# A change to a kernel

A Trainium2 kernel in raw Bass. Each change is traced through the code before it is run; then its result is given, and at the end why.

## The inputs

From the reference program:

~~~python
kernel_name = 'mk_adj_resnorm_d2_adj_r2_864c64'
~~~

The reference program's inputs, by name, type and shape:

~~~text
x: float32 [16, 512, 128]
adj: float32 [16, 512, 512]
L1_gnn_w_se: float32 [3, 128]
L1_gnn_b_se: float32 [3]
L1_gnn_conv1_w: float32 [128, 128, 1]
L1_gnn_bn1_g: float32 [128]
L1_gnn_bn1_b: float32 [128]
L1_gnn_bn1_m: float32 [128]
L1_gnn_bn1_v: float32 [128]
L1_gnn_conv2_w: float32 [128, 128, 17]
L1_gnn_bn2_g: float32 [128]
L1_gnn_bn2_b: float32 [128]
L1_gnn_bn2_m: float32 [128]
L1_gnn_bn2_v: float32 [128]
L1_gnn_w_msg: float32 [128, 128]
L1_gnn_b_msg: float32 [128]
L1_gnn_w_ih: float32 [384, 256]
L1_gnn_b_ih: float32 [384]
L1_gnn_w_hh: float32 [384, 128]
L1_gnn_b_hh: float32 [384]
~~~

## The kernel

This version passes the check below. Parts that the changes do not touch are left out, as marked.

~~~python
from contextlib import ExitStack
import numpy as np
import concourse.bass as bass
from concourse import mybir
F32 = mybir.dt.float32
F32R = mybir.dt.float32r
ALU = mybir.AluOpType
ACT = mybir.ActivationFunctionType
AX = mybir.AxisListType
B, N, D = 16, 512, 128
T = N // 128
SE = 3
TAPS = 17
PAD = TAPS // 2
HT = (TAPS + 1) // 2
HALF = N // 2
HW = HALF + PAD
EPS = 1e-5
MIN_NORM = 1e-15
MAX_NORM = 1.0 - 0.004
ARTANH_MAX = float(np.float32(1 - 1e-07))
SERIES_BELOW = 0.25
SERIES = [1.0 / (2 * k + 1) for k in range(8)]
(V_G1, V_B1, V_M1, V_V1, V_G2, V_B2, V_M2, V_V2, V_IR, V_IZ, V_IN, V_HR, V_HZ, V_HN, V_SE) = range(15)
N_VEC = 15
(C_MU, C_NU, C_AA, C_BA, C_CA, C_AB, C_BB, C_CB) = range(8)
(W_SC1, W_BI1, W_SC2, W_BI2, W_HR, W_HZ, W_N, W_HHN, W_NU, W_T1, W_T2, W_T3, W_T4) = range(13)
# ... lines 28 to 42 left out
def build(nc, x, adj_t, w_conv2, w_gru, w_small, vectors, b_msg, rows_const, ident_in, out):
    with ExitStack() as ctx:
        def sem(name):
            return ctx.enter_context(nc.semaphore(name))
        def sb(name, shape, dt=F32, where=ctx):
            return where.enter_context(nc.sbuf_tensor(name, shape, dt))
        def psum(name):
            return ctx.enter_context(nc.psum_tensor(name, [128, 512], F32))
        bank_a = [psum("bank_a0"), psum("bank_a1")]
        bank_c = psum("bank_c")
        bank_p = psum("bank_p")
        bank_x = psum("bank_x")
        bank_y = psum("bank_y")
# ... lines 56 to 58 left out
        adj_hi = sb("adj_hi", [128, T, N], F32R)
        adj_lo = sb("adj_lo", [128, T, N], F32R)
        conv_hi = sb("conv_hi", [128, 3, HT, 128], F32R)
        conv_lo = sb("conv_lo", [128, 3, HT, 128], F32R)
        gru_hi = sb("gru_hi", [128, 9, 128], F32R)
        gru_lo = sb("gru_lo", [128, 9, 128], F32R)
        small_hi = sb("small_hi", [128, 3, 128], F32R)
        small_lo = sb("small_lo", [128, 3, 128], F32R)
        ident = sb("ident", [128, 128])
        vec = sb("vec", [128, N_VEC])
# ... lines 69 to 75 stand in the diff
        xt = sb("xt", [128, T, 128])
        xt_hi = sb("xt_hi", [128, T, 128], F32R)
        xt_lo = sb("xt_lo", [128, T, 128], F32R)
        supp = sb("supp", [128, N])
        supp_sq = sb("supp_sq", [128, T, 128])
        ss = sb("ss", [128, T])
        norm0 = sb("norm0", [128, T])
# ... lines 83 to 86 left out
        y1 = sb("y1", [128, T, 128])
        st1 = sb("st1", [128, T, 6])
        mv1 = sb("mv1", [128, 3, T])
        ve1 = sb("ve1", [128, T])
# ... lines 91 to 94 left out
        x1t_lo = [sb(f"x1t_lo{i}", [128, N], F32R) for i in range(2)]
        h = sb("h", [128, 3, HW])
# ... lines 97 to 111 stand in the diff
        am_lo = sb("am_lo", [128, T, N], F32R)
        msg = sb("msg", [128, T, 128])
# ... lines 114 to 124 left out
        xc_hi = sb("xc_hi", [128, N], F32R)
        xc_lo = sb("xc_lo", [128, N], F32R)
# ... lines 127 to 135 left out
        y2 = sb("y2", [128, T, 128])
        st2 = sb("st2", [128, T, 6])
        mv2 = sb("mv2", [128, 3, T])
# ... lines 139 to 157 stand in the diff
        xr_dram = x.rearrange("b (t p) d -> b p t d", p=128)
        adj_dram = adj_t.rearrange("b (t p) i -> b p t i", p=128)
        out_dram = out.rearrange("b (t p) d -> b p t d", p=128)
        def row_of(dram, b):
            return dram[b] if isinstance(b, int) else dram[bass.ds(b, 1)].rearrange("a p t d -> (a p) t d")
        def cast_r(ap):
            return ap
# ... lines 165 to 199 stand in the diff
                store(n - 3, 0)
                load(n + 1, 0)
                store(n - 2, 1)
            load(B - 1, 1)
            for b in range(B - 4, B):
                store(b, b % 2)
            for par in range(2):
# ... lines 207 to 223 stand in the diff
                pool.tensor_tensor(xt[:], x_rows[par][:], a_all, ALU.mult).then_inc(S["xt_done"], 1)
                pool.tensor_tensor(xt_hi[:], x_rows[par][:], a_all, ALU.mult).then_inc(S["xt_hi_done"], 1)
                pool.wait_ge(S["xt_done"], n + 1)
                pool.wait_ge(S["xt_hi_done"], n + 1)
                pool.tensor_tensor(xt_lo[:], xt[:], xt_hi[:].bitcast(F32), ALU.subtract).then_inc(S["xt_lo_done"], 1)
            def adj_low(n, par):
                for t in range(T):
                    pool.wait_ge(S["adj_hi_done"], at(n, T, t + 1))
                    pool.tensor_tensor(adj_lo[:, t, :], adj_sb[par][:, t, :], adj_hi[:, t, :].bitcast(F32),
# ... lines 233 to 239 stand in the diff
                pool.wait_ge(S["nn_done"], t + 1)
                pool.tensor_tensor(xd[:], x1t[par][:], nn[:], ALU.subtract).then_inc(S["xd_done"], 1)
# ... lines 242 to 277 stand in the diff
                    act.wait_ge(S["supp_mm"], n)
                for t in range(T):
# ... lines 280 to 286 stand in the diff
                    act.activation(supp_sq[:, t, :], bank_x[:, t * 128:(t + 1) * 128], ACT.Square,
                                   accum_out=ss[:, t:t + 1]).then_inc(S["ss_done"], 1)
            def front_tanh(n):
                act.wait_ge(S["norm_done"], n + 1)
                act.activation(th[:], norm[:], ACT.Tanh).then_inc(S["th_done"], 1)
            def front_x1t(n, par):
                act.wait_ge(S["x1t_mm"], n + 1)
                act.activation(x1t_hi[par][:], bank_x[:], ACT.Copy)
                act.activation(x1t[par][:], bank_x[:], ACT.Copy).then_inc(S["x1t_out"], 1)
                act.activation(x1_bias[:], bank_x[:], ACT.Identity, bias=der[:, W_BI2:W_BI2 + 1]
                               ).then_inc(S["x1t_out"], 1)
# ... lines 298 to 329 left out
            def main_exp(b, t):
                act.wait_ge(S["dist_mm"], at(b, T, t + 1))
                act.activation(e[:, t, :], bank_a[t % 2][:], ACT.Exp, scale=2.0).then_inc(S["exp_done"], 1)
            def main_amhi(b, t):
                act.wait_ge(S["am_done"], at(b, T, t + 1))
                act.activation(am_hi[:, t, :], e[:, t, :], ACT.Copy).then_inc(S["amhi_done"], 1)
            def main_conv_hi(b):
                act.wait_ge(S["cv_done"], b + 1)
                act.activation(xc_hi[:], cv[:], ACT.Relu).then_inc(S["xc_hi_done"], 1)
# ... lines 339 to 386 stand in the diff
            def small(ins):
                steps[0] += 1
                ins.then_inc(S["small_step"], 1)
                dve.wait_ge(S["small_step"], steps[0])
            for buf in (h, h_hi, h_lo):
# ... lines 392 to 460 stand in the diff
                dve.wait_ge(S["norm_done"], n + 1)
                dve.reciprocal(rnorm[:], norm[:]).then_inc(S["rnorm_done"], 1)
                dve.wait_ge(S["rnorm_done"], n + 1)
                dve.wait_ge(S["th_done"], n + 1)
                dve.scalar_tensor_tensor(fac[:], th[:], MAX_NORM, rnorm[:], ALU.min, ALU.mult).then_inc(S["fac_done"], 1)
            def front_y1(n, par):
                dve.wait_ge(S["fac_done"], n + 1)
                for t in range(T):
                    dve.scalar_tensor_tensor(y1[:, t, :], bank_x[:, t * 128:(t + 1) * 128], fac[:, t:t + 1],
                                             x_rows[par][:, t, :], ALU.mult, ALU.add).then_inc(S["y1_done"], 1)
            def stats(y, st, mv, ve, b, y_sem, y_per, st_sem, mv_sem, ve_sem):
# ... lines 472 to 484 left out
            def front_x1(n, par):
                if not (isinstance(n, int) and n < 2):
                    dve.wait_ge(S["y2_done"], n - 1)
                dve.wait_ge(S["pow_v1"], n + 1)
                for t in range(T):
                    dve.tensor_scalar(x1_rows[par][:, t, :], y1[:, t, :], mv1[:, 0, t:t + 1], rstd1[:, t:t + 1],
                                      ALU.subtract, ALU.mult).then_inc(S["x1_done"], 1)
# ... lines 492 to 501 left out
                dve.tensor_tensor(un[:], bank_p[:], un[:], ALU.add).then_inc(S["npre_done"], 1)
            def tail_o(t):
                dve.wait_ge(S["xd_done"], t + 1)
                dve.wait_ge(S["tz_done"], t + 1)
                dve.scalar_tensor_tensor(xd[:], tz[:], 1.0, xd[:], ALU.add, ALU.mult).then_inc(S["gate_done"], 1)
                dve.wait_ge(S["gate_done"], t + 1)
                dve.scalar_tensor_tensor(o[:], xd[:], 0.5, nn[:], ALU.mult, ALU.add).then_inc(S["o_done"], 1)
            def tail_y2(t, par):
                dve.wait_ge(S["out_mm"], t + 1)
                dve.tensor_tensor(y2[:], bank_w[:].rearrange("p (t d) -> p t d", t=T), x1_rows[par][:], ALU.add
# ... lines 512 to 524 stand in the diff
                dve.wait_ge(S["hhi_done"], b + 1)
                dve.tensor_tensor(h_lo[:, 0:2, :], h[:, 0:2, :], h_hi[:, 0:2, :].bitcast(F32), ALU.subtract
                                  ).then_inc(S["hlo_done"], 1)
                dve.tensor_tensor(h[:, 2, :], h[:, 0, :], h[:, 1, :], ALU.add).then_inc(S["hsum_done"], 1)
# ... lines 529 to 531 left out
                dve.tensor_tensor(h_lo[:, 2, :], h[:, 2, :], h_hi[:, 2, :].bitcast(F32), ALU.subtract
                                  ).then_inc(S["slo_done"], 1)
            def main_q(b):
                dve.wait_ge(S["smix_done"], b + 1)
                dve.scalar_tensor_tensor(q[:], bank_y[:], vec[:, V_SE:V_SE + 1], s_mix[:], ALU.add, ALU.mult
                                         ).then_inc(S["q_done"], 1)
                dve.wait_ge(S["q_done"], b + 1)
                dve.tensor_copy(q_hi[:], q[:]).then_inc(S["qhi_done"], 1)
            def main_dab(b):
                dve.wait_ge(S["qhi_done"], b + 1)
                dve.wait_ge(S["tatb_done"], at(b, 2, 2))
                dve.scalar_tensor_tensor(da[:], q_hi[:].bitcast(F32), rows[:, C_CA:C_CA + 1], ta[:], ALU.mult, ALU.add
                                         ).then_inc(S["da_done"], 1)
# ... lines 545 to 550 stand in the diff
            def main_msglo(b):
                dve.wait_ge(S["msg_hi_done"], b + 1)
                dve.scalar_tensor_tensor(msg_lo[:], msg[:], 0.0, msg_hi[:].bitcast(F32), ALU.max, ALU.subtract
                                         ).then_inc(S["msglo_done"], 1)
            def main_am(b, par, t):
                dve.wait_ge(S["exp_done"], at(b, T, t + 1))
                dve.tensor_tensor(e[:, t, :], e[:, t, :], adj_sb[par][:, t, :], ALU.mult).then_inc(S["am_done"], 1)
            def main_amlo(b, t):
                dve.wait_ge(S["amhi_done"], at(b, T, t + 1))
                dve.tensor_tensor(am_lo[:, t, :], e[:, t, :], am_hi[:, t, :].bitcast(F32), ALU.subtract
                                  ).then_inc(S["amlo_done"], 1)
            def main_conv(b):
# ... lines 563 to 566 left out
                for g in range(2):
                    ins = dve.scalar_tensor_tensor(zv[:, g, :], bank_p[:, 0:HALF], der[:, W_SC2:W_SC2 + 1],
# ... lines 569 to 571 left out
                dve.scalar_tensor_tensor(cv[:].rearrange("p (m g) -> p g m", g=2),
                                         bank_c[:].rearrange("p (g m) -> p g m", g=2), der[:, W_SC2:W_SC2 + 1],
                                         zv, ALU.mult, ALU.add).then_inc(S["cv_done"], 1)
            def main_conv_lo(b):
                dve.wait_ge(S["xc_hi_done"], b + 1)
                dve.scalar_tensor_tensor(xc_lo[:], cv[:], 0.0, xc_hi[:].bitcast(F32), ALU.max, ALU.subtract
                                         ).then_inc(S["xc_lo_done"], 1)
# ... lines 579 to 585 stand in the diff
                main_h(b)
                main_q(b)
                main_msgv(b)
                main_dab(b)
# ... lines 590 to 637 stand in the diff
                pe.matmul(out_ap, w_hi, v_hi, start=start, stop=False)
                pe.matmul(out_ap, w_lo, v_hi, start=False, stop=False)
                return pe.matmul(out_ap, w_hi, v_lo, start=False, stop=stop)
            def front_support(n):
# ... lines 642 to 648 stand in the diff
                pe.wait_ge(S["supp_out"], n + 1)
                for t in range(T):
                    last = pe.transpose(bank_x[:, t * 128:(t + 1) * 128], supp[:, t * 128:(t + 1) * 128], ident[:])
                last.then_inc(S["srow_mm"], 1)
            def front_x1t(n, par):
                for t in range(T):
                    pe.wait_ge(S["x1_done"], at(n, T, t + 1))
                    last = pe.transpose(bank_x[:, t * 128:(t + 1) * 128], x1_rows[par][:, t, :], ident[:])
                last.then_inc(S["x1t_mm"], 1)
            def tail_rows(t):
                pe.wait_ge(S["o_done"], t + 1)
                for k in range(T):
                    last = pe.transpose(bank_w[:, k * 128:(k + 1) * 128], o[:, k * 128:(k + 1) * 128], ident[:])
                last.then_inc(S["out_mm"], 1)
            def conv_part(b, p, which):
# ... lines 664 to 667 left out
                for s in range(HT):
                    last = pe.matmul(out_ap, w[:, p, s, :], v[:, sig, s:s + HALF],
                                     start=which == 0 and s == 0, stop=which == 2 and s == HT - 1)
                return last
            def dist(b, t):
                pe.matmul(bank_a[t % 2][:], da[:, t * 128:(t + 1) * 128], db[:], start=True, stop=True
# ... lines 674 to 680 stand in the diff
                pe.wait_ge(S["x1t_lo_done"], b + 1)
                passes(bank_x[:], small_hi[:, 0, :], small_lo[:, 0, :], xh[:], xl[:]).then_inc(S["conv1_done"], 1)
# ... lines 683 to 689 stand in the diff
                    pe.wait_ge(S["msgv_done"], b)
                for k in range(T):
# ... lines 692 to 761 stand in the diff
    import concourse.bacc as _bacc
# ... lines 763 to 793 left out
~~~

## The check

Each version is built for the chip and then run in the instruction-level simulator with its race detector on. The run must end, and the outputs must be finite and agree with the reference within bounds. A version can fail by a data race, a semaphore race, a deadlock, NaN or inf, wrong values, a read of memory that it has not written, or a refusal by the build. The simulator fills memory that was never written with NaN and refuses most reads of bytes that still belong to an earlier tile.

## Change 1, to the kernel above

~~~diff
--- before.py
+++ after.py
@@ -69,7 +69,6 @@
         rows = sb("rows", [128, 8])
         der = sb("der", [128, 13])
         bmsg = sb("bmsg", [128, T, 128])
-        half_pow = sb("half_pow", [128, T])
         neg_half_pow = sb("neg_half_pow", [128, T])
         art = sb("art", [128, (B + 1) * T])
         x_rows = [sb(f"x_rows{i}", [128, T, 128]) for i in range(2)]
@@ -97,15 +96,18 @@
         h_hi = sb("h_hi", [128, 3, HW], F32R)
         h_lo = sb("h_lo", [128, 3, HW], F32R)
         x1_bias = sb("x1_bias", [128, N])
+        sm = [sb(f"sm{i}", [128, B * T]) for i in range(8)]
+        pow_half = sb("pow_half", [128, B * T])
+        nbias2 = sb("nbias2", [128, T])
         prep = ExitStack()
-        CH = 4
-        NB = B * T // CH
-        x_all = [sb(f"x_all{c}", [128, NB, 128], where=prep) for c in range(CH)]
+        EARLY = 2
+        CHUNKS = [(2, 6), (6, 11), (11, B)]
+        x_all = [sb(f"x_all{c}", [128, (b1 - b0) * T, 128], where=prep) for c, (b0, b1) in enumerate(CHUNKS)]
+        x_sq = [sb(f"x_sq{i}", [128, T, 128], where=prep) for i in range(EARLY)]
         w2_st = sb("w2_st", [128, TAPS, 128], where=prep)
         filt = sb("filt", [128, 2, HT, 128], where=prep)
         gru_st = sb("gru_st", [128, 9, 128], where=prep)
         small_st = sb("small_st", [128, 3, 128], where=prep)
-        sm = [sb(f"sm{i}", [128, B * T], where=prep) for i in range(8)]
         prep.close()
         e = sb("e", [128, T, N])
         am_hi = sb("am_hi", [128, T, N], F32R)
@@ -139,19 +141,19 @@
         ve2 = sb("ve2", [128, T])
         rstd2 = sb("rstd2", [128, T])
         y_out = [sb(f"y_out{i}", [128, T, 128]) for i in range(2)]
-        names = """prep_x0 prep_x1 prep_x2 prep_x3 prep_w2 prep_gru prep_small prep_vec adj_in0 adj_in1
+        names = """prep_x0 prep_x1 prep_x2 prep_rows prep_ident prep_bmsg prep_w2 prep_gru prep_small prep_vec adj_in0 adj_in1
             x_in0 x_in1 stored0 stored1
-            sq_done ssum_done small_step root_done ln_done ln_ready art_done pool_const pad_done
-            vec_step vec_eps vec_pow vec_done filt_done wsplit_hi wsplit_lo
+            sq_early sq_done ssum_early ssum_done ss_ready small_step root_done ln_done ln_ready art_done pool_const pad_done
+            vec_step vec_eps vec_pow vec_done filt_done filt_split conv_hi_done gru_hi_done small_lo_done conv_lo_done gru_lo_done
             xt_done xt_hi_done xt_lo_done adj_hi_done adj_lo_done pow_ns pow_v1 pow_v2 xd_done
             conv1_done se_done msg_mm ghn_mm conv_p1 conv2_done dist_mm supp_mm srow_mm out_mm nmp_mm
             r_mm z_mm n_mm x1t_mm
-            tr_done tz_done h_done smix_done nn_done msg_hi_done ghn_done tatb_done exp_done
+            tr_done tz_done h_done smix_done small_hi_done nn_done msg_hi_done ghn_done tatb_done exp_done
             supp_out ss_done th_done xc_hi_done nm_hi_done x1t_out
             un_done npre_done hhi_done hlo_done hsum_done shi_done slo_done q_done qhi_done da_done dadb_done
             msgv_done msglo_done gate_done o_done am_done amhi_done amlo_done norm_done rnorm_done fac_done
             y1_done st1_done mv1_done ve1_done x1_done cz_done cv_done xc_lo_done
-            y2_done st2_done mv2_done ve2_done out_done nm_lo_done x1t_lo_done""".split()
+            y2_done st2_done mv2_done ve2_done nb2_done out_done nm_lo_done x1t_lo_done""".split()
         S = {n: sem(n) for n in names}
         def at(b, per, k):
             return b * per + k
@@ -165,35 +167,34 @@
         block = ctx.enter_context(nc.Block())
         @block.sync
         def _(sp):
-            def load_x(b, par, turn):
+            def load_x(b, par):
                 sp.dma_start(x_rows[par][:], row_of(xr_dram, b)).then_inc(S[f"x_in{par}"], 16)
-            def load_adj(b, par, turn):
+            def load_adj(b, par):
                 sp.dma_start(adj_sb[par][:], row_of(adj_dram, b)).then_inc(S[f"adj_in{par}"], 16)
             def load(n, par):
                 sp.wait_ge(S["y1_done"], at(n - 2, T, T))
-                load_x(n, par, None)
+                load_x(n, par)
                 sp.wait_ge(S["am_done"], at(n - 2, T, T))
                 sp.wait_ge(S["adj_lo_done"], at(n - 2, T, T))
-                load_adj(n, par, None)
+                load_adj(n, par)
             def store(b, par):
                 sp.wait_ge(S["out_done"], at(b, T, T))
                 sp.dma_start(row_of(out_dram, b), y_out[par][:]).then_inc(S[f"stored{par}"], 16)
-            x_chunks = x.rearrange("(c b) (t p) d -> c p (b t) d", c=CH, p=128)
             sp.dma_start(vec[:], vectors).then_inc(S["prep_vec"], 16)
-            sp.dma_start(rows[:], rows_const).then_inc(S["prep_vec"], 16)
-            for c in range(CH):
-                sp.dma_start(x_all[c][:], x_chunks[c]).then_inc(S[f"prep_x{c}"], 16)
-                if c == 0:
-                    sp.dma_start(small_st[:], w_small).then_inc(S["prep_small"], 16)
-                    sp.dma_start(w2_st[:], w_conv2).then_inc(S["prep_w2"], 16)
-            sp.dma_start(ident[:], ident_in).then_inc(S["prep_vec"], 16)
+            sp.dma_start(rows[:], rows_const).then_inc(S["prep_rows"], 16)
+            load_x(0, 0)
+            load_x(1, 1)
+            load_adj(0, 0)
+            sp.dma_start(small_st[:], w_small).then_inc(S["prep_small"], 16)
+            sp.dma_start(w2_st[:], w_conv2).then_inc(S["prep_w2"], 16)
+            sp.dma_start(ident[:], ident_in).then_inc(S["prep_ident"], 16)
+            sp.dma_start(gru_st[:], w_gru).then_inc(S["prep_gru"], 16)
             sp.dma_start(bmsg[:], b_msg.rearrange("(a c d) -> a c d", a=1, c=1).to_broadcast([128, T, 128])
-                         ).then_inc(S["prep_vec"], 16)
-            load_x(0, 0, None)
-            load_adj(0, 0, None)
-            sp.dma_start(gru_st[:], w_gru).then_inc(S["prep_gru"], 16)
-            load_x(1, 1, None)
-            load_adj(1, 1, None)
+                         ).then_inc(S["prep_bmsg"], 16)
+            for c, (b0, b1) in enumerate(CHUNKS):
+                sp.dma_start(x_all[c][:], x[b0:b1].rearrange("b (t p) d -> p (b t) d", p=128)
+                             ).then_inc(S[f"prep_x{c}"], 16)
+            load_adj(1, 1)
             load(2, 0)
             with sp.Fori(3, B - 1, 2) as n:
                 load(n, 1)
@@ -207,17 +208,21 @@
                 sp.wait_ge(S[f"stored{par}"], 16 * (B // 2))
         @block.gpsimd
         def _(pool):
-            pool.memset(half_pow[:], 0.5).then_inc(S["pool_const"], 1)
+            pool.memset(pow_half[:], 0.5).then_inc(S["pool_const"], 1)
             pool.memset(neg_half_pow[:], -0.5).then_inc(S["pool_const"], 1)
             pool.wait_ge(S["pool_const"], 2)
             pool.wait_ge(S["vec_eps"], 2)
             pool.tensor_tensor(der[:, W_T3:W_T3 + 2], der[:, W_T1:W_T1 + 2], neg_half_pow[:, 0:2], ALU.pow
                                ).then_inc(S["vec_pow"], 1)
+            def roots(part, b0, b1):
+                pool.wait_ge(S["ss_ready"], part)
+                c = slice(b0 * T, b1 * T)
+                pool.tensor_tensor(sm[1][:, c], sm[0][:, c], pow_half[:, c], ALU.pow).then_inc(S["root_done"], 1)
             def xt_split(n, par, turn):
                 pool.wait_ge(S[f"x_in{par}"], turn)
-                if isinstance(n, int) and n == 0:
-                    pool.wait_ge(S["art_done"], 1)
-                else:
+                if isinstance(n, int):
+                    pool.wait_ge(S["art_done"], 1 if n < EARLY else 2)
+                if not (isinstance(n, int) and n == 0):
                     pool.wait_ge(S["supp_mm"], n)
                 a = art[:, n * T:(n + 1) * T] if isinstance(n, int) else art[:, bass.ds(n * T, T)]
                 a_all = a.unsqueeze(2).to_broadcast([128, T, 128])
@@ -233,7 +238,7 @@
                                        ALU.subtract).then_inc(S["adj_lo_done"], 1)
             def front_pows(n):
                 pool.wait_ge(S["ss_done"], at(n, T, T))
-                pool.tensor_tensor(norm0[:], ss[:], half_pow[:], ALU.pow).then_inc(S["pow_ns"], 1)
+                pool.tensor_tensor(norm0[:], ss[:], pow_half[:, 0:T], ALU.pow).then_inc(S["pow_ns"], 1)
                 pool.wait_ge(S["ve1_done"], n + 1)
                 pool.tensor_tensor(rstd1[:], ve1[:], neg_half_pow[:], ALU.pow).then_inc(S["pow_v1"], 1)
             def tail_xd(t, par):
@@ -242,36 +247,44 @@
             def tail_pow(t):
                 pool.wait_ge(S["ve2_done"], t + 1)
                 pool.tensor_tensor(rstd2[:], ve2[:], neg_half_pow[:], ALU.pow).then_inc(S["pow_v2"], 1)
-            def step(b, par, first=False, last=False, in_turn=None):
+            def step(b, par, first=False, front=True, ahead=None):
                 n, t = b + 1, b - 1
-                if not last:
-                    xt_split(n, 1 - par, in_turn)
                 if not first:
                     tail_xd(t, 1 - par)
-                if not last:
-                    adj_low(n, 1 - par)
+                if front:
                     front_pows(n)
+                if ahead is not None:
+                    xt_split(b + 2, par, ahead)
                 if not first:
                     tail_pow(t)
+                if ahead is not None:
+                    adj_low(b + 2, par)
+            roots(1, 0, EARLY)
+            adj_low(0, 0)
             xt_split(0, 0, 16)
-            adj_low(0, 0)
             front_pows(0)
-            step(0, 0, first=True, in_turn=16)
-            with pool.Fori(1, B - 1, 2) as b:
-                step(b, 1, in_turn=8 * b + 24)
-                step(b + 1, 0, in_turn=8 * b + 24)
-            step(B - 1, 1, last=True)
+            xt_split(1, 1, 16)
+            adj_low(1, 1)
+            roots(2, EARLY, B)
+            step(0, 0, first=True, ahead=32)
+            with pool.Fori(1, B - 3, 2) as b:
+                step(b, 1, ahead=8 * b + 24)
+                step(b + 1, 0, ahead=8 * b + 40)
+            step(B - 3, 1, ahead=16 * (B // 2))
+            step(B - 2, 0)
+            step(B - 1, 1, front=False)
             tail_xd(B - 1, 1)
             tail_pow(B - 1)
         @block.scalar
         def _(act):
-            for c in range(CH):
-                act.wait_ge(S[f"prep_x{c}"], 16)
-                act.activation(x_all[c][:], x_all[c][:], ACT.Square).then_inc(S["sq_done"], 1)
-            act.wait_ge(S["ssum_done"], CH + 1)
-            act.activation(sm[1][:], sm[0][:], ACT.Sqrt).then_inc(S["root_done"], 1)
-            act.wait_ge(S["ln_ready"], 1)
-            act.activation(sm[5][:], sm[4][:], ACT.Ln).then_inc(S["ln_done"], 1)
+            act.wait_ge(S["x_in0"], 16)
+            act.activation(x_sq[0][:], x_rows[0][:], ACT.Square).then_inc(S["sq_early"], 1)
+            act.wait_ge(S["x_in1"], 16)
+            act.activation(x_sq[1][:], x_rows[1][:], ACT.Square).then_inc(S["sq_early"], 1)
+            def logs(part, b0, b1):
+                act.wait_ge(S["ln_ready"], part)
+                c = slice(b0 * T, b1 * T)
+                act.activation(sm[5][:, c], sm[4][:, c], ACT.Ln).then_inc(S["ln_done"], 1)
             def adj_high(n, par, turn):
                 act.wait_ge(S[f"adj_in{par}"], turn)
                 if not (isinstance(n, int) and n == 0):
@@ -280,7 +293,7 @@
                     act.activation(adj_hi[:, t, :], adj_sb[par][:, t, :], ACT.Copy).then_inc(S["adj_hi_done"], 1)
             def front_support(n):
                 act.wait_ge(S["supp_mm"], n + 1)
-                act.activation(supp[:], bank_y[:], ACT.Copy).then_inc(S["supp_out"], 1)
+                act.activation(supp[:], bank_p[:], ACT.Copy).then_inc(S["supp_out"], 1)
             def front_squares(n):
                 act.wait_ge(S["srow_mm"], n + 1)
                 for t in range(T):
@@ -339,48 +352,79 @@
             def main_nm_hi(b):
                 act.wait_ge(S["nmp_mm"], b + 1)
                 act.activation(nm_hi[:], bank_y[:], ACT.Copy).then_inc(S["nm_hi_done"], 1)
-            def step(b, par, first=False, last=False, in_turn=None):
+            def tail_out(t, par, stored):
+                act.wait_ge(S["nb2_done"], t + 1)
+                if stored is not None:
+                    act.wait_ge(S[f"stored{par}"], stored)
+                for k in range(T):
+                    act.activation(y_out[par][:, k, :], y2[:, k, :], ACT.Identity, bias=nbias2[:, k:k + 1],
+                                   scale=rstd2[:, k:k + 1]).then_inc(S["out_done"], 1)
+            def step(b, par, first=False, front=True, ahead=None, stored=None):
                 n, t = b + 1, b - 1
                 if not first:
                     tail_rz(t)
                 main_h(b)
                 main_mix(b)
-                if not last:
-                    adj_high(n, 1 - par, in_turn)
                 if not first:
                     tail_n(t)
                 main_tab(b)
                 main_msg(b)
                 main_ghn(b)
+                if front:
+                    front_support(n)
                 main_exp(b, 0)
                 main_exp(b, 1)
-                if not last:
-                    front_support(n)
+                if front:
+                    front_squares(n)
+                main_amhi(b, 0)
+                main_amhi(b, 1)
                 main_exp(b, 2)
                 main_exp(b, 3)
-                if not last:
-                    front_squares(n)
-                for k in range(T):
-                    main_amhi(b, k)
-                if not last:
+                if front:
                     front_tanh(n)
+                main_amhi(b, 2)
+                main_amhi(b, 3)
+                if first:
+                    logs(2, EARLY, B)
                 main_conv_hi(b)
                 main_nm_hi(b)
-                if not last:
+                if front:
                     front_x1t(n, 1 - par)
+                if ahead is not None:
+                    adj_high(b + 2, par, ahead)
+                if not first:
+                    tail_out(t, 1 - par, stored)
+            logs(1, 0, EARLY)
             adj_high(0, 0, 16)
+            act.wait_ge(S["prep_small"], 16)
+            act.activation(small_hi[:], small_st[:], ACT.Copy).then_inc(S["small_hi_done"], 1)
+            act.wait_ge(S["filt_split"], 1)
+            act.activation(conv_hi[:, 1:3, :, :], filt[:], ACT.Copy).then_inc(S["conv_hi_done"], 1)
+            act.activation(conv_hi[:, 0, :, :], w2_st[:, 0:TAPS:2, :], ACT.Copy).then_inc(S["conv_hi_done"], 1)
+            act.wait_ge(S["prep_gru"], 16)
+            act.activation(gru_hi[:], gru_st[:], ACT.Copy).then_inc(S["gru_hi_done"], 1)
+            for c in range(len(CHUNKS)):
+                act.wait_ge(S[f"prep_x{c}"], 16)
+                act.activation(x_all[c][:], x_all[c][:], ACT.Square).then_inc(S["sq_done"], 1)
+                if c == 0:
+                    front_support(0)
+                    front_squares(0)
+                    front_tanh(0)
             act.wait_ge(S["vec_done"], 1)
-            front_support(0)
-            front_squares(0)
-            front_tanh(0)
             front_x1t(0, 0)
-            step(0, 0, first=True, in_turn=16)
-            with act.Fori(1, B - 1, 2) as b:
-                step(b, 1, in_turn=8 * b + 24)
-                step(b + 1, 0, in_turn=8 * b + 24)
-            step(B - 1, 1, last=True)
+            adj_high(1, 1, 16)
+            step(0, 0, first=True, ahead=32)
+            step(1, 1, ahead=32)
+            step(2, 0, ahead=48)
+            with act.Fori(3, B - 3, 2) as b:
+                step(b, 1, ahead=8 * b + 24, stored=8 * b - 8)
+                step(b + 1, 0, ahead=8 * b + 40, stored=8 * b - 8)
+            step(B - 3, 1, ahead=16 * (B // 2), stored=8 * (B - 3) - 8)
+            step(B - 2, 0, stored=8 * (B - 3) - 8)
+            step(B - 1, 1, front=False, stored=8 * (B - 1) - 8)
             tail_rz(B - 1)
             tail_n(B - 1)
+            tail_out(B - 1, 1, 8 * (B - 1) - 8)
         @block.vector
         def _(dve):
             steps = [0]
@@ -392,69 +436,70 @@
                 v = buf[:] if buf is h else buf[:].bitcast(F32)
                 dve.memset(v[:, :, 0:PAD // 2], 0.0)
                 dve.memset(v[:, :, PAD // 2 + HALF:HW], 0.0).then_inc(S["pad_done"], 1)
-            dve.wait_ge(S["prep_vec"], 64)
+            dve.wait_ge(S["prep_vec"], 16)
+            dve.wait_ge(S["prep_rows"], 16)
             dve.tensor_scalar(der[:, W_T1:W_T1 + 1], vec[:, V_V1:V_V1 + 1], EPS, None, ALU.add).then_inc(S["vec_eps"], 1)
             dve.tensor_scalar(der[:, W_T2:W_T2 + 1], vec[:, V_V2:V_V2 + 1], EPS, None, ALU.add).then_inc(S["vec_eps"], 1)
+            def roots_in(part, b0, b1):
+                c = slice(b0 * T, b1 * T)
+                dve.tensor_scalar(sm[0][:, c], sm[0][:, c], MIN_NORM * MIN_NORM, None, ALU.max
+                                  ).then_inc(S["ss_ready"], 1)
+            def log_in(part, b0, b1):
+                c = slice(b0 * T, b1 * T)
+                dve.wait_ge(S["root_done"], part)
+                small(dve.tensor_scalar(sm[2][:, c], sm[1][:, c], MIN_NORM, None, ALU.max))
+                small(dve.tensor_scalar(sm[3][:, c], sm[2][:, c], ARTANH_MAX, None, ALU.min))
+                small(dve.tensor_scalar(sm[6][:, c], sm[3][:, c], -1.0, 1.0, ALU.mult, ALU.add))
+                small(dve.reciprocal(sm[6][:, c], sm[6][:, c]))
+                dve.tensor_scalar(sm[7][:, c], sm[3][:, c], SERIES_BELOW, None, ALU.is_lt)
+                dve.scalar_tensor_tensor(sm[4][:, c], sm[3][:, c], 1.0, sm[6][:, c], ALU.add, ALU.mult
+                                         ).then_inc(S["ln_ready"], 1)
+                dve.wait_ge(S["ln_ready"], part)
+                small(dve.tensor_tensor(sm[3][:, c], sm[3][:, c], sm[3][:, c], ALU.mult))
+                small(dve.tensor_scalar(sm[6][:, c], sm[3][:, c], SERIES[-1], None, ALU.mult))
+                for k in SERIES[-2:0:-1]:
+                    small(dve.scalar_tensor_tensor(sm[6][:, c], sm[6][:, c], k, sm[3][:, c], ALU.add, ALU.mult))
+                small(dve.tensor_scalar(sm[6][:, c], sm[6][:, c], SERIES[0], None, ALU.add))
+                small(dve.reciprocal(sm[2][:, c], sm[2][:, c]))
+            def art_out(part, b0, b1):
+                c = slice(b0 * T, b1 * T)
+                dve.wait_ge(S["ln_done"], part)
+                small(dve.scalar_tensor_tensor(sm[5][:, c], sm[5][:, c], 0.5, sm[2][:, c], ALU.mult, ALU.mult))
+                small(dve.tensor_tensor(sm[6][:, c], sm[6][:, c], sm[5][:, c], ALU.subtract))
+                small(dve.tensor_tensor(sm[6][:, c], sm[6][:, c], sm[7][:, c], ALU.mult))
+                dve.tensor_tensor(art[:, c], sm[5][:, c], sm[6][:, c], ALU.add).then_inc(S["art_done"], 1)
+            for i in range(EARLY):
+                dve.wait_ge(S["sq_early"], i + 1)
+                dve.tensor_reduce(sm[0][:, i * T:(i + 1) * T], x_sq[i][:], AX.X, ALU.add).then_inc(S["ssum_early"], 1)
+            dve.wait_ge(S["ssum_early"], EARLY)
+            roots_in(1, 0, EARLY)
             small(dve.tensor_tensor(der[:, W_HR:W_HR + 2], vec[:, V_IR:V_IR + 2], vec[:, V_HR:V_HR + 2], ALU.add))
             small(dve.tensor_scalar(der[:, W_HR:W_HR + 2], der[:, W_HR:W_HR + 2], 0.5, None, ALU.mult))
             small(dve.tensor_scalar(der[:, W_HHN:W_HHN + 1], vec[:, V_HN:V_HN + 1], 0.5, None, ALU.mult))
             small(dve.tensor_tensor(der[:, W_NU:W_NU + 1], vec[:, V_SE:V_SE + 1], rows[:, C_MU:C_MU + 1], ALU.mult))
             small(dve.tensor_tensor(der[:, W_NU:W_NU + 1], der[:, W_NU:W_NU + 1], rows[:, C_NU:C_NU + 1], ALU.add))
+            log_in(1, 0, EARLY)
+            art_out(1, 0, EARLY)
             dve.wait_ge(S["vec_pow"], 1)
             for k, (g, bb, m, sc, bi) in enumerate(((V_G1, V_B1, V_M1, W_SC1, W_BI1), (V_G2, V_B2, V_M2, W_SC2, W_BI2))):
                 small(dve.tensor_tensor(der[:, sc:sc + 1], vec[:, g:g + 1], der[:, W_T3 + k:W_T3 + k + 1], ALU.mult))
                 small(dve.tensor_tensor(der[:, bi:bi + 1], vec[:, m:m + 1], der[:, sc:sc + 1], ALU.mult))
-                small(dve.tensor_tensor(der[:, bi:bi + 1], vec[:, bb:bb + 1], der[:, bi:bi + 1], ALU.subtract))
-            dve.engine_nop().then_inc(S["vec_done"], 1) if False else dve.tensor_copy(
-                der[:, W_N:W_N + 1], vec[:, V_IN:V_IN + 1]).then_inc(S["vec_done"], 1)
-            def sums(c):
-                dve.wait_ge(S["sq_done"], c + 1)
-                dve.tensor_reduce(sm[0][:, c * NB:(c + 1) * NB], x_all[c][:], AX.X, ALU.add).then_inc(S["ssum_done"], 1)
-            sums(0)
-            dve.wait_ge(S["prep_small"], 16)
-            small(dve.tensor_copy(small_hi[:], small_st[:]))
-            dve.tensor_tensor(small_lo[:], small_st[:], small_hi[:].bitcast(F32), ALU.subtract).then_inc(S["wsplit_lo"], 1)
-            sums(1)
+                ins = dve.tensor_tensor(der[:, bi:bi + 1], vec[:, bb:bb + 1], der[:, bi:bi + 1], ALU.subtract)
+            ins.then_inc(S["vec_done"], 1)
             dve.wait_ge(S["prep_w2"], 16)
             even = w2_st[:, 0:TAPS:2, :]
             odd = w2_st[:, 1:TAPS:2, :]
             dve.tensor_tensor(filt[:, 0, 0:HT - 1, :], odd, even[:, 0:HT - 1, :], ALU.subtract)
             dve.tensor_scalar(filt[:, 0, HT - 1, :], even[:, HT - 1, :], -1.0, None, ALU.mult)
             dve.tensor_tensor(filt[:, 1, 1:HT, :], odd, even[:, 1:HT, :], ALU.subtract)
-            small(dve.tensor_scalar(filt[:, 1, 0, :], even[:, 0, :], -1.0, None, ALU.mult))
-            dve.tensor_copy(conv_hi[:, 0, :, :], even)
-            small(dve.tensor_copy(conv_hi[:, 1:3, :, :], filt[:]))
-            sums(2)
-            dve.tensor_tensor(conv_lo[:, 0, :, :], even, conv_hi[:, 0, :, :].bitcast(F32), ALU.subtract)
-            dve.tensor_tensor(conv_lo[:, 1:3, :, :], filt[:], conv_hi[:, 1:3, :, :].bitcast(F32), ALU.subtract
-                              ).then_inc(S["wsplit_lo"], 1)
-            sums(3)
-            dve.wait_ge(S["ssum_done"], CH)
-            dve.tensor_scalar(sm[0][:], sm[0][:], MIN_NORM * MIN_NORM, None, ALU.max).then_inc(S["ssum_done"], 1)
-            dve.wait_ge(S["root_done"], 1)
-            small(dve.reciprocal(sm[2][:], sm[1][:]))
-            small(dve.tensor_tensor(sm[2][:], sm[0][:], sm[2][:], ALU.mult))
-            small(dve.tensor_tensor(sm[2][:], sm[1][:], sm[2][:], ALU.add))
-            small(dve.tensor_scalar(sm[2][:], sm[2][:], 0.5, MIN_NORM, ALU.mult, ALU.max))
-            small(dve.tensor_scalar(sm[3][:], sm[2][:], ARTANH_MAX, None, ALU.min))
-            small(dve.tensor_scalar(sm[6][:], sm[3][:], -1.0, 1.0, ALU.mult, ALU.add))
-            small(dve.reciprocal(sm[6][:], sm[6][:]))
-            small(dve.scalar_tensor_tensor(sm[4][:], sm[3][:], 1.0, sm[6][:], ALU.add, ALU.mult))
-            dve.tensor_scalar(sm[7][:], sm[3][:], SERIES_BELOW, None, ALU.is_lt).then_inc(S["ln_ready"], 1)
-            small(dve.tensor_tensor(sm[3][:], sm[3][:], sm[3][:], ALU.mult))
-            small(dve.tensor_scalar(sm[6][:], sm[3][:], SERIES[-1], None, ALU.mult))
-            for c in SERIES[-2:0:-1]:
-                small(dve.scalar_tensor_tensor(sm[6][:], sm[6][:], c, sm[3][:], ALU.add, ALU.mult))
-            small(dve.tensor_scalar(sm[6][:], sm[6][:], SERIES[0], None, ALU.add))
-            small(dve.reciprocal(sm[2][:], sm[2][:]))
-            dve.wait_ge(S["ln_done"], 1)
-            small(dve.scalar_tensor_tensor(sm[5][:], sm[5][:], 0.5, sm[2][:], ALU.mult, ALU.mult))
-            small(dve.tensor_tensor(sm[6][:], sm[6][:], sm[5][:], ALU.subtract))
-            small(dve.tensor_tensor(sm[6][:], sm[6][:], sm[7][:], ALU.mult))
-            dve.tensor_tensor(art[:, 0:B * T], sm[5][:], sm[6][:], ALU.add).then_inc(S["art_done"], 1)
-            dve.wait_ge(S["prep_gru"], 16)
-            small(dve.tensor_copy(gru_hi[:], gru_st[:]))
-            dve.tensor_tensor(gru_lo[:], gru_st[:], gru_hi[:].bitcast(F32), ALU.subtract).then_inc(S["wsplit_lo"], 1)
+            dve.tensor_scalar(filt[:, 1, 0, :], even[:, 0, :], -1.0, None, ALU.mult).then_inc(S["filt_split"], 1)
+            dve.wait_ge(S["small_hi_done"], 1)
+            dve.tensor_tensor(small_lo[:], small_st[:], small_hi[:].bitcast(F32), ALU.subtract).then_inc(S["small_lo_done"], 1)
+            dve.wait_ge(S["conv_hi_done"], 1)
+            dve.tensor_tensor(conv_lo[:, 1:3, :, :], filt[:], conv_hi[:, 1:3, :, :].bitcast(F32), ALU.subtract)
+            dve.wait_ge(S["conv_hi_done"], 2)
+            dve.tensor_tensor(conv_lo[:, 0, :, :], even, conv_hi[:, 0, :, :].bitcast(F32), ALU.subtract
+                              ).then_inc(S["conv_lo_done"], 1)
             def front_factor(n):
                 dve.wait_ge(S["pow_ns"], n + 1)
                 dve.tensor_scalar(norm[:], norm0[:], MIN_NORM, None, ALU.max).then_inc(S["norm_done"], 1)
@@ -512,13 +557,10 @@
                                   ).then_inc(S["y2_done"], 1)
             def tail_stats(t):
                 stats(y2, st2, mv2, ve2, t, "y2_done", 1, "st2_done", "mv2_done", "ve2_done")
-            def tail_out(t, par, stored):
+            def tail_bias(t):
                 dve.wait_ge(S["pow_v2"], t + 1)
-                if stored is not None:
-                    dve.wait_ge(S[f"stored{par}"], stored)
-                for k in range(T):
-                    dve.tensor_scalar(y_out[par][:, k, :], y2[:, k, :], mv2[:, 0, k:k + 1], rstd2[:, k:k + 1],
-                                      ALU.subtract, ALU.mult).then_inc(S["out_done"], 1)
+                dve.scalar_tensor_tensor(nbias2[:], mv2[:, 0, :], -1.0, rstd2[:], ALU.mult, ALU.mult
+                                         ).then_inc(S["nb2_done"], 1)
             def main_h(b):
                 dve.wait_ge(S["h_done"], b + 1)
                 dve.tensor_copy(h_hi[:, 0:2, :], h[:, 0:2, :]).then_inc(S["hhi_done"], 1)
@@ -545,6 +587,8 @@
                 dve.scalar_tensor_tensor(db[:], q_hi[:].bitcast(F32), rows[:, C_CB:C_CB + 1], tb[:], ALU.mult, ALU.add
                                          ).then_inc(S["dadb_done"], 1)
             def main_msgv(b):
+                if isinstance(b, int) and b == 0:
+                    dve.wait_ge(S["prep_bmsg"], 16)
                 dve.wait_ge(S["msg_mm"], b + 1)
                 dve.tensor_tensor(msg[:], bank_w[:].rearrange("p (t d) -> p t d", t=T), bmsg[:], ALU.add
                                   ).then_inc(S["msgv_done"], 1)
@@ -579,7 +623,7 @@
             def main_nm_lo(b):
                 dve.wait_ge(S["nm_hi_done"], b + 1)
                 dve.tensor_tensor(nm_lo[:], bank_y[:], nm_hi[:].bitcast(F32), ALU.subtract).then_inc(S["nm_lo_done"], 1)
-            def step(b, par, first=False, last=False, stored=None):
+            def step(b, par, first=False, front=True):
                 n, t = b + 1, b - 1
                 if not first:
                     tail_un(t)
@@ -590,48 +634,58 @@
                 if not first:
                     tail_o(t)
                 main_msglo(b)
-                for k in (0, 1):
-                    main_am(b, par, k)
-                for k in (0, 1):
-                    main_amlo(b, k)
-                for k in (2, 3):
-                    main_am(b, par, k)
-                for k in (2, 3):
-                    main_amlo(b, k)
-                if not last:
+                main_am(b, par, 0)
+                main_am(b, par, 1)
+                main_amlo(b, 0)
+                if front:
                     front_factor(n)
                     front_y1(n, 1 - par)
                     stats(y1, st1, mv1, ve1, n, "y1_done", T, "st1_done", "mv1_done", "ve1_done")
+                main_am(b, par, 2)
+                main_am(b, par, 3)
+                if not first:
+                    tail_y2(t, 1 - par)
+                main_amlo(b, 1)
+                main_amlo(b, 2)
+                if front:
+                    front_x1(n, 1 - par)
+                main_amlo(b, 3)
+                if first:
+                    dve.wait_ge(S["ssum_done"], len(CHUNKS))
+                    art_out(2, EARLY, B)
                 main_conv(b)
-                if not first:
-                    tail_y2(t, 1 - par)
-                if not last:
-                    front_x1(n, 1 - par)
                 main_conv_lo(b)
                 if not first:
                     tail_stats(t)
                 main_nm_lo(b)
-                if not last:
+                if front:
                     front_x1lo(n, 1 - par)
                 if not first:
-                    tail_out(t, 1 - par, stored)
-            front_factor(0)
-            front_y1(0, 0)
-            stats(y1, st1, mv1, ve1, 0, "y1_done", T, "st1_done", "mv1_done", "ve1_done")
-            front_x1(0, 0)
+                    tail_bias(t)
+            for c, (b0, b1) in enumerate(CHUNKS):
+                dve.wait_ge(S["sq_done"], c + 1)
+                dve.tensor_reduce(sm[0][:, b0 * T:b1 * T], x_all[c][:], AX.X, ALU.add).then_inc(S["ssum_done"], 1)
+                if c == 0:
+                    front_factor(0)
+                    front_y1(0, 0)
+                    stats(y1, st1, mv1, ve1, 0, "y1_done", T, "st1_done", "mv1_done", "ve1_done")
+                    front_x1(0, 0)
+            dve.wait_ge(S["ssum_done"], len(CHUNKS))
+            roots_in(2, EARLY, B)
             front_x1lo(0, 0)
+            dve.wait_ge(S["gru_hi_done"], 1)
+            dve.tensor_tensor(gru_lo[:], gru_st[:], gru_hi[:].bitcast(F32), ALU.subtract).then_inc(S["gru_lo_done"], 1)
+            log_in(2, EARLY, B)
             step(0, 0, first=True)
-            step(1, 1)
-            step(2, 0)
-            with dve.Fori(3, B - 1, 2) as b:
-                step(b, 1, stored=8 * b - 8)
-                step(b + 1, 0, stored=8 * b - 8)
-            step(B - 1, 1, last=True, stored=16 * ((B - 4) // 2 + 1))
+            with dve.Fori(1, B - 1, 2) as b:
+                step(b, 1)
+                step(b + 1, 0)
+            step(B - 1, 1, front=False)
             tail_un(B - 1)
             tail_o(B - 1)
             tail_y2(B - 1, 1)
             tail_stats(B - 1)
-            tail_out(B - 1, 1, 16 * ((B - 3) // 2 + 1))
+            tail_bias(B - 1)
         @block.tensor
         def _(pe):
             def passes(out_ap, w_hi, w_lo, v_hi, v_lo, start=True, stop=True):
@@ -642,7 +696,7 @@
                 pe.wait_ge(S["xt_lo_done"], n + 1)
                 for t in range(T):
                     pe.wait_ge(S["adj_lo_done"], at(n, T, t + 1))
-                    last = passes(bank_y[:], xt_hi[:, t, :], xt_lo[:, t, :], adj_hi[:, t, :], adj_lo[:, t, :],
+                    last = passes(bank_p[:], xt_hi[:, t, :], xt_lo[:, t, :], adj_hi[:, t, :], adj_lo[:, t, :],
                                   start=t == 0, stop=t == T - 1)
                 last.then_inc(S["supp_mm"], 1)
             def front_rows(n):
@@ -674,7 +728,7 @@
                           ).then_inc(S["dist_mm"], 1)
             def gate(out_ap, g, src, v_hi, v_lo, start, stop):
                 return passes(out_ap, gru_hi[:, 3 * src + g, :], gru_lo[:, 3 * src + g, :], v_hi, v_lo, start, stop)
-            def step(b, par, first=False, last=False):
+            def step(b, par, first=False, front=True):
                 n, t = b + 1, b - 1
                 xh, xl = x1t_hi[par], x1t_lo[par]
                 pe.wait_ge(S["x1t_out"], at(b, 2, 2))
@@ -683,7 +737,9 @@
                 if not first:
                     pe.wait_ge(S["nm_lo_done"], b)
                 passes(bank_y[:], small_hi[:, 1, :], small_lo[:, 1, :], xh[:], xl[:]).then_inc(S["se_done"], 1)
-                if not first:
+                if first:
+                    pe.wait_ge(S["gru_lo_done"], 1)
+                else:
                     pe.wait_ge(S["ghn_done"], b)
                 gate(bank_v[:], 2, 0, xh[:], xl[:], True, True).then_inc(S["ghn_mm"], 1)
                 if not first:
@@ -692,70 +748,72 @@
                     tile = slice(k * 128, (k + 1) * 128)
                     ins = passes(bank_w[:, tile], xh[:, tile], xl[:, tile], small_hi[:, 2, :], small_lo[:, 2, :])
                 ins.then_inc(S["msg_mm"], 1)
-                pe.wait_ge(S["hhi_done"], b + 1)
+                if front:
+                    if not first:
+                        pe.wait_ge(S["npre_done"], b)
+                    front_support(n)
+                pe.wait_ge(S["hlo_done"], b + 1)
                 conv_part(b, 1, 0)
                 conv_part(b, 1, 1)
-                pe.wait_ge(S["hlo_done"], b + 1)
+                pe.wait_ge(S["dadb_done"], b + 1)
+                if not first:
+                    pe.wait_ge(S["tr_done"], b)
+                dist(b, 0)
+                if not first:
+                    pe.wait_ge(S["tz_done"], b)
+                dist(b, 1)
+                if front:
+                    pe.wait_ge(S["h_done"], b + 1)
+                    front_rows(n)
                 conv_part(b, 1, 2)
                 conv_part(b, 2, 0)
-                pe.wait_ge(S["dadb_done"], b + 1)
-                if not first:
-                    pe.wait_ge(S["tr_done"], b)
-                dist(b, 0)
-                if not first:
-                    pe.wait_ge(S["tz_done"], b)
-                dist(b, 1)
-                pe.wait_ge(S["q_done"], b + 1)
-                if not last:
-                    front_support(n)
                 for k in (2, 3):
                     pe.wait_ge(S["exp_done"], at(b, T, k - 1))
                     dist(b, k)
+                if not first:
+                    pe.wait_ge(S["msgv_done"], b + 1)
+                    tail_rows(t)
                 conv_part(b, 2, 1)
-                if not last:
-                    pe.wait_ge(S["h_done"], b + 1)
-                    front_rows(n)
                 conv_part(b, 2, 2)
-                if not first:
+                if not front:
                     pe.wait_ge(S["npre_done"], b)
                 pe.wait_ge(S["slo_done"], b + 1)
                 conv_part(b, 0, 0)
                 conv_part(b, 0, 1)
                 conv_part(b, 0, 2).then_inc(S["conv2_done"], 1)
-                if not first:
-                    pe.wait_ge(S["msgv_done"], b + 1)
-                    tail_rows(t)
+                pe.wait_ge(S["q_done"], b + 1)
                 pe.wait_ge(S["msglo_done"], b + 1)
                 for k in range(T):
                     pe.wait_ge(S["amlo_done"], at(b, T, k + 1))
                     ins = passes(bank_y[:], msg_hi[:, k, :], msg_lo[:, k, :], am_hi[:, k, :], am_lo[:, k, :],
                                  start=k == 0, stop=k == T - 1)
                 ins.then_inc(S["nmp_mm"], 1)
+                if front:
+                    front_x1t(n, 1 - par)
                 pe.wait_ge(S["exp_done"], at(b, T, 4))
                 gate(bank_a[0][:], 0, 0, xh[:], xl[:], True, False)
                 gate(bank_a[1][:], 1, 0, xh[:], xl[:], True, False)
                 pe.wait_ge(S["cv_done"], b + 1)
                 pe.wait_ge(S["xc_lo_done"], b + 1)
                 gate(bank_a[0][:], 0, 1, xc_hi[:], xc_lo[:], False, False)
-                if not last:
-                    front_x1t(n, 1 - par)
+                gate(bank_p[:], 2, 1, xc_hi[:], xc_lo[:], True, False)
                 gate(bank_a[1][:], 1, 1, xc_hi[:], xc_lo[:], False, False)
-                gate(bank_p[:], 2, 1, xc_hi[:], xc_lo[:], True, False)
                 pe.wait_ge(S["nm_lo_done"], b + 1)
                 gate(bank_a[0][:], 0, 2, nm_hi[:], nm_lo[:], False, True).then_inc(S["r_mm"], 1)
                 gate(bank_p[:], 2, 2, nm_hi[:], nm_lo[:], False, True).then_inc(S["n_mm"], 1)
                 gate(bank_a[1][:], 1, 2, nm_hi[:], nm_lo[:], False, True).then_inc(S["z_mm"], 1)
-            pe.wait_ge(S["prep_vec"], 64)
             front_support(0)
+            pe.wait_ge(S["prep_ident"], 16)
             front_rows(0)
             front_x1t(0, 0)
-            pe.wait_ge(S["wsplit_lo"], 3)
+            pe.wait_ge(S["small_lo_done"], 1)
+            pe.wait_ge(S["conv_lo_done"], 1)
             pe.wait_ge(S["pad_done"], 3)
             step(0, 0, first=True)
             with pe.Fori(1, B - 1, 2) as b:
                 step(b, 1)
                 step(b + 1, 0)
-            step(B - 1, 1, last=True)
+            step(B - 1, 1, front=False)
             tail_rows(B - 1)
 def kernel(**inputs):
     import numpy as _np
~~~

### Trace

1. The diff in order.
 - SBUF: `half_pow` goes; `pow_half`, `nbias2` and a permanent `sm` arrive. `x_all` becomes three chunks for batches 2..15, and `x_sq` is added.
 - Semaphores: `prep_vec` is split, and early, hi/lo and `nb2_done` names are added.
 - SP: new load order.
 - Pool: `roots` by `pow`; `xt_split`/`adj_low` run two batches ahead.
 - ACT: early squares, `logs`, weight high parts, `tail_out`; support is read from `bank_p`.
 - DVE: art in two parts, the `W_N` copy dropped, `tail_bias`, reordered step.
 - PE: support into `bank_p`, reordered step, new prologue waits.

2. Prep overlay. Bytes per partition: `x_all` 8192+10240+10240, `x_sq` 4096, `w2_st` 8704, `filt` 9216, `gru_st` at 50688..55296, `small_st` to 56832. If later tensors reuse this from the base, `e`, `am_hi`, `am_lo` and `msg` cover 0..26624, all `x_all`. Could ACT write `e` while DVE still reduces a chunk? `main_exp(0,0)` needs `dist_mm`, which needs `dadb_done` from DVE, which first passed `dve.wait_ge(S["ssum_done"], len(CHUNKS))`. That closes it. `w2_st`, `filt` and `small_st` are read before `conv_lo_done` and `small_lo_done`, both awaited by PE before step 0. `gru_st` is read until `gru_lo_done`, which PE awaits only after `se_done`, so `main_mix(0)` could overlap that read. The address of `s_mix` is in left-out lines 114 to 124. Eleven tensors of 2 KiB there would end at 49152, below 50688, but the lines are not printed.

3. Art, part 1. ACT squares `x_rows[0]` and `[1]` after `x_in0`, `x_in1` at 16. DVE reduces after `sq_early` 1 and 2, then `ssum_early` 2, `ss_ready` 1. Pool `roots(1)` is ahead of every `adj_low`, so `root_done` 1 comes. `log_in` gives `ln_ready` 1, ACT `logs(1)` answers, and `art_done` becomes 1. `pow_half` is written and awaited by `pool.wait_ge(S["pool_const"], 2)`. The squares' read of `x_rows[0]` precedes `load(2)`, which waits for `y1_done` 4, downstream of art. `x_in0` cannot exceed 16 before that.

4. Art, part 2. Does `log_in(2)` hang? It waits `root_done` 2. Pool reaches `roots(2)` after `adj_low(1, 1)`, which needs `adj_hi_done` 8 from ACT `adj_high(1, 1, 16)`, after `front_x1t(0, 0)`. That needs DVE `front_x1(0)`, issued before `log_in(2)`. No cycle. ACT `logs(2)` follows `main_amhi(0,3)`; DVE `art_out(2)` follows `main_amlo(0,3)`. Pool's `xt_split(2)` needs `art_done` 2 but comes after `front_pows(1)`, on which DVE depends. Fine.

5. Weight splits. `filt_split` rides on the last of four DVE writes; VectorE is strict FIFO. ACT waits for it before reading `filt`, and it also implies `prep_w2`. `conv_lo` waits `conv_hi_done` 1 and 2, `small_lo` waits `small_hi_done`, `gru_lo` waits `gru_hi_done`. PE waits all three lows before use. `prep_ident` precedes `front_rows(0)`; `prep_bmsg` precedes `main_msgv(0)`; DVE waits `prep_rows`.

6. Dropped copy. `der[:, W_N]` is no longer written. No printed line reads it; the bias of `tail_n` stands in left-out lines. If it reads `der[:, W_N:...]`, that is a read of memory that the kernel has not written. The old form (`engine_nop ... if False else`) suggests a carrier for `vec_done`, but that is open. `vec_done` now rides on the last `W_BI2` write, behind all the other `der` writes.

7. Turn values. `adj_high(b+2)`: step 0 wants 32 (loads 0, 2), step 1 wants 32, step 2 wants 48. Loop b=3 gives 48 for load 5, and step 4 gives 64 for load 6. b=11 gives 112 for load 13, and step 12 gives 128 for load 14. Step 13 gives 128 for load 15. Pool at b=1 gives 32 and 48. All match.
 `stored`: step 3 (t=2) waits 16, store 0. Step 4 waits 16 on `stored1`, store 1. Step 13 waits 96, six stores 0..10. Step 14 waits 96, step 15 waits 112, the tail 112. All match, and no later store can exceed them before its own `out_done`.

8. SP deadlock. Loop n=3: load 3, store 0, load 4, store 1. Store 0 needs `tail_out(0)` at the end of ACT step 1, after `adj_high(3)`, whose load is already issued. Store 1 needs `tail_pow(1)`, after `xt_split(4)`, whose load precedes it. In the middle, load 5 needs `y1_done` of 3 and `am_done` of 3, both ahead of ACT's end of step 3. No cycle.

9. `bank_p`. Support n is written after `npre_done` b, so DVE has read the last n-gate. In step 0, `front_rows(0)` already waited `supp_out` 1. `conv_part(b, 0, 0)` comes after `front_rows(n)`, which waits `supp_out` n+1; in step 15 `if not front` waits `npre_done`. The gate's start in `bank_p` follows `cv_done`. No collision or lost sum. `bank_y` keeps `q_done` before the message sum and `nm_lo_done` before se. In `bank_a`, dist waits `tr_done`/`tz_done`, and the gates wait for four exps.

10. `bank_w`. `tail_rows(t)` waits `msgv_done` b+1. Must the next msg matmuls wait for `y2`? PE waits `x1t_out` of b, which needs `x1_done` of b, issued after `dve.wait_ge(S["y2_done"], n - 1)`. Closed. The same wait protects `x1_rows`.

11. `tail_out` on ACT. Can DVE overwrite `y2` for t+1 while ACT reads t? `tail_y2` follows `tail_o`, which waits `tz_done` t+1. That comes from `tail_rz`, behind `tail_out(t)` on ACT, and the Trainium skill's PSUM page states ScalarE's queue is strict FIFO. `rstd2` and `nbias2` are rewritten further down the same chain. The value y2·rstd − mean·rstd is the same normalization.

12. Step order. DVE: am 0, am 1, amlo 0, `front_factor`. It needs `pow_ns` (ACT squares after exp 1, PE rows after dist 1) and `th_done` (after exp 2, 3). PE dist 2, 3 needs only `exp_done` 1 and 2. ACT's `main_amhi` 0, 1 needs am 0, 1, already issued. PE `tail_rows` needs `o_done`, before `main_msglo`. Step 15 skips the front parts on every engine. In `bank_c`, part 2 starts after part 1's last pass, so the cleared bits harm nothing.
 `adj_lo` and `xt` are rewritten only after `supp_mm` b+2 is reached by `xt_split`, ahead of `adj_low`. `x1t` is overwritten after `tail_o` waited `xd_done`.

13. Weighing. No printed line shows a fault. The riskiest new access is ACT's delayed read of `y2`, closed by `dve.wait_ge(S["tz_done"], t + 1)` in `tail_o`. What remains is unseen: a reader of `W_N` and the overlay under `gru_st`. The forecast is a pass.

Verdict before the run: it passes the check (chance of passing: 76 in 100).

### Result

The version passed the check.

## Why change 1 passed

A near version deadlocked:

~~~text
DeadlockException: Deadlock detected!
simulate(): machine quiescent with 37 timeline(s) still parked — deadlock:
  core 0 I-1293: parked on SemWait { wait: SyncWait { sync_type: semaphore, id: 208, ant_name: Some("y2_done"), wait_mode: sem_ge_reg, wait_value: None, wait_reg: Some("DVE_DVE___fori_1177_i_snap_1180") }, receive_overhead_ns: 11 }
  core 0 I-2022: parked on SemWait { wait: SyncWait { sync_type: semaphore, id: 196, ant_name: Some("amlo_done"), wait_mode: sem_ge_reg, wait_value: None, wait_reg: Some("PE_tmp_2019") }, receive_overhead_ns: 29 }
[cut]
~~~

From that version to this one:

~~~diff
--- before.py
+++ after.py
@@ -270,5 +270,5 @@
             with pool.Fori(1, B - 3, 2) as b:
                 step(b, 1, ahead=8 * b + 24)
-                step(b + 1, 0, ahead=8 * b + 32)
+                step(b + 1, 0, ahead=8 * b + 40)
             step(B - 3, 1, ahead=16 * (B // 2))
             step(B - 2, 0)
@@ -419,5 +419,5 @@
             with act.Fori(3, B - 3, 2) as b:
                 step(b, 1, ahead=8 * b + 24, stored=8 * b - 8)
-                step(b + 1, 0, ahead=8 * b + 32, stored=8 * b - 8)
+                step(b + 1, 0, ahead=8 * b + 40, stored=8 * b - 8)
             step(B - 3, 1, ahead=16 * (B // 2), stored=8 * (B - 3) - 8)
             step(B - 2, 0, stored=8 * (B - 3) - 8)
@@ -644,4 +644,6 @@
                 main_am(b, par, 2)
                 main_am(b, par, 3)
+                if not first:
+                    tail_y2(t, 1 - par)
                 main_amlo(b, 1)
                 main_amlo(b, 2)
@@ -653,6 +655,4 @@
                     art_out(2, EARLY, B)
                 main_conv(b)
-                if not first:
-                    tail_y2(t, 1 - par)
                 main_conv_lo(b)
                 if not first:
@@ -771,4 +771,7 @@
                     pe.wait_ge(S["exp_done"], at(b, T, k - 1))
                     dist(b, k)
+                if not first:
+                    pe.wait_ge(S["msgv_done"], b + 1)
+                    tail_rows(t)
                 conv_part(b, 2, 1)
                 conv_part(b, 2, 2)
@@ -779,7 +782,4 @@
                 conv_part(b, 0, 1)
                 conv_part(b, 0, 2).then_inc(S["conv2_done"], 1)
-                if not first:
-                    pe.wait_ge(S["msgv_done"], b + 1)
-                    tail_rows(t)
                 pe.wait_ge(S["q_done"], b + 1)
                 pe.wait_ge(S["msglo_done"], b + 1)
~~~

The easiest place to break is the order inside the Vector `step`. `front_x1(n)` contains `dve.wait_ge(S["y2_done"], n - 1)`. With `n, t = b + 1, b - 1` that wait asks for b, and only `tail_y2(t, 1 - par)` of the same step raises `y2_done` to b. Here `tail_y2` is issued after `main_am(b, par, 3)`, ahead of `front_x1`, so the queue supplies its own count before it waits.

In the near version `tail_y2` stood after `main_conv(b)`, below `front_x1`. Step 0 skips the wait, since n = 1. At the first loop trip, b = 1, `y2_done` is 0 and the wait wants 1. The only instruction that could raise it is behind the wait. The message shows I-1293 parked on `y2_done` with the loop register `DVE_DVE___fori_1177_i_snap_1180`. I-2022, on `amlo_done`, is likely the Tensor engine's wait for `main_amlo(b, 3)`, which also lies behind `front_x1`. The kernel before the change had `tail_y2` above `front_x1` too.

The deciding rule is read from the code, and the near version's message confirms it: a wait on an engine's queue cannot be met by a later instruction of that queue.

On a chip. No chip run of this version is shown, and a pass in the simulator leaves that open.

The trace in hindsight. The forecast was right, but the nearest risk was not closed. Step 10 quotes the `y2_done` wait as protection for `bank_w` and `x1_rows`; step 12 walks the Vector order. Neither asks whether `tail_y2` comes before that wait.

Step 11 is false: "`tail_o`, which waits `tz_done` t+1". For the overwrite by batch t+1, `tail_o(t+1)` waits for t+2. The count t+1 belongs to `tail_rz(t)`, issued ahead of `tail_out(t)`. The ordering still holds with t+2.

Steps 2 and 6 rested on left-out lines, as did the body of `tail_rz` in step 11. The result settles, for the simulator, the doubts over `W_N` and the `gru_st` overlay.

To carry over. When work is reordered within one engine's step, check for each wait whose count that same engine raises that the raising instruction comes earlier in the queue, at the first trip where the wait is active.
